# A change to a kernel

A Trainium2 kernel in Tile for eight cores. Each change is traced through the code before it is run; then its result is given, and at the end why.

## The inputs

From the reference program:

~~~python
kernel_name = 'mk_conv_preact_d2_conv_nhwc96_ab3936'
~~~

The reference program's inputs, by name, type and shape, before any split over the cores:

~~~text
x: bfloat16 [16, 64, 64, 96]
L0_conv_W1: bfloat16 [384, 96]
L0_conv_b1: bfloat16 [384]
L0_conv_W2: bfloat16 [96, 384]
L0_conv_b2: bfloat16 [96]
L0_conv_coef: bfloat16 [384, 3]
L1_conv_W_in: bfloat16 [384, 96]
L1_conv_conv_w: bfloat16 [192, 3]
L1_conv_conv_b: bfloat16 [192]
L1_conv_W_x: bfloat16 [38, 192]
L1_conv_W_dt: bfloat16 [192, 6]
L1_conv_b_dt: bfloat16 [192]
L1_conv_A_log: bfloat16 [192, 16]
L1_conv_D: bfloat16 [192]
L1_conv_W_out: bfloat16 [96, 192]
~~~

## The kernel

This version passes the check below. Lines that stand in the diff are not repeated here, as marked.

~~~python
import numpy as np
import concourse.bass as bass
import concourse.tile as tile
from concourse import mybir
BF = mybir.dt.bfloat16
F32 = mybir.dt.float32
AF = mybir.ActivationFunctionType
OP = mybir.AluOpType
H = W = 64
C = 96
L = H * W
HID = 384
NH, NW = 97, 98
NWH = NW // 2
DI, NS, DTR = 192, 16, 6
KP = 512
NCH = L // (2 * KP)
WCOL = L // 2 + 4
def input_shard_spec():
    return {"x": (("core_a", "core_b", "hbm"), None, None, None)}
def _up(n):
    k = np.arange(-32, 33)
    a = 2 * np.pi * (np.arange(n)[:, None] / n - np.arange(64)[None, :] / 64)
    return np.cos(a[:, :, None] * k).sum(-1) / 64
def _down(n):
    k = np.arange(-32, 33)
    r = np.where(np.abs(k) == 32, 0.5, 1.0)
    a = 2 * np.pi * (np.arange(64)[:, None] / 64 - np.arange(n)[None, :] / n)
    return (np.cos(a[:, :, None] * k) * r).sum(-1) / n
def _tables():
    cols, parts = {}, []
    def put(name, a):
        t = np.zeros((128, a.shape[1]), np.float32)
        t[: a.shape[0]] = a
        cols[name] = (sum(p.shape[1] for p in parts), a.shape[1])
        parts.append(t)
    p = np.arange(128)
    put("ident", np.eye(128))
    put("uw", _up(NW).T)
    uh = _up(NH).T
    put("uh0", np.concatenate([uh, 0 * uh]))
# ... lines 42 to 48 stand in the diff
    nc = tc.nc
    V, S, G, PE, SP = nc.vector, nc.scalar, nc.gpsimd, nc.tensor, nc.sync
    tab, cols = _tables()
    tabd = nc.inline_tensor(tab)
    gm = np.kron(np.eye(32), np.full((3, 3), 1.0 / 3)).astype(np.float32)
    gmd = nc.inline_tensor(gm)
    from contextlib import ExitStack
    with ExitStack() as es:
        const = es.enter_context(tc.sbuf_pool(name="const", bufs=1))
        big = es.enter_context(tc.sbuf_pool(name="big", bufs=1))
        wk = es.enter_context(tc.sbuf_pool(name="wk", bufs=2))
        ps = es.enter_context(tc.psum_pool(name="ps", bufs=1))
        dram = es.enter_context(tc.tile_pool(name="dram", bufs=1, space=bass.MemoryType.DRAM))
        nbuf = {"A": 2, "B": 2, "Y": 2, "M": 2}
        def bank(tag, name="bk"):
            return ps.tile([128, 512], F32, name=name + tag, tag=tag, bufs=nbuf[tag])
        class Cyc:
            def __init__(self, tags):
                self.tags, self.i = tags, 0
# ... lines 68 to 79 stand in the diff
        gmt = const.tile([C, C], F32, name="gmt")
        SP.dma_start(out=gmt[:], in_=gmd[:, :])
        def T(name):
            o, n = cols[name]
            return tb[:, o : o + n]
        ident = T("ident")
        raw = big.tile([128, 2, WCOL], BF, name="raw", tag="dl1_1")
        rawf = raw[:].rearrange("p a b -> p (a b)")
        used = [0]
        def ld(parts, dims, src, eng=None, p0=0):
            n = int(np.prod(dims))
            v = rawf[p0 : p0 + parts, used[0] : used[0] + n]
            used[0] += n
            if len(dims) > 1:
                v = v.rearrange("p (a b) -> p a b", b=dims[-1])
            (eng or SP).dma_start(out=v, in_=src)
            return v
        coef = ld(128, [3, 3], ins["L0_conv_coef"].rearrange("(t p) c -> p t c", p=128), S)
        W1 = ld(128, [3, C], ins["L0_conv_W1"].rearrange("(t p) c -> p t c", p=128), S)
        W2 = ld(C, [HID], ins["L0_conv_W2"][:, :], S)
        b1c = ld(128, [3], ins["L0_conv_b1"].rearrange("(t p) -> p t", p=128), S)
        b1r = const.tile([C + 1, HID], BF, name="b1r")
        S.dma_start(out=b1r[C : C + 1, :], in_=ins["L0_conv_b1"][None, :])
        b2c = ld(C, [1], ins["L0_conv_b2"][:, None], S)
        Win = ld(96, [4, C], ins["L1_conv_W_in"].rearrange("(t p) c -> p t c", p=96))
        cw = ld(96, [2, 3], ins["L1_conv_conv_w"].rearrange("(t p) c -> p t c", p=96))
        Wx = ld(38, [DI], ins["L1_conv_W_x"][:, :])
        Wdt = ld(96, [2, DTR], ins["L1_conv_W_dt"].rearrange("(t p) c -> p t c", p=96))
        Wout = ld(C, [DI], ins["L1_conv_W_out"][:, :])
        def ldvec(name, src, n):
            t = const.tile([128, 2, n], BF, name=name + "b")
            SP.dma_start(out=t[:, 0, :], in_=src[0:128])
            SP.dma_start(out=t[0:64, 1, :], in_=src[128:192])
            SP.dma_start(out=t[64:128, 1, :], in_=src[128:192])
            f = const.tile([128, 2, n], F32, name=name)
            V.tensor_copy(f[:], t[:])
            return f
        convb = ldvec("convb", ins["L1_conv_conv_b"][:, None], 1)
        bdt = ldvec("bdt", ins["L1_conv_b_dt"][:, None], 1)
        Dv = ldvec("Dv", ins["L1_conv_D"][:, None], 1)
        Al = ldvec("Al", ins["L1_conv_A_log"], NS)
        cyc = Cyc(["M", "A", "M", "A", "A", "B"])
        def tr(out, in_, n_in, scale=None):
            t = cyc()
            f = in_.shape[-1]
            PE.matmul(t[0:f, 0:n_in], in_, ident[0:n_in, 0:n_in], start=True, stop=True)
            V.tensor_copy(out, t[0:f, 0:n_in])
        coff = const.tile([128, 3, 3], F32, name="coff")
        V.tensor_copy(coff[:], coef[:])
        b1f = const.tile([128, 3], F32, name="b1f")
        V.tensor_copy(b1f[:], b1c[:])
        b2f = const.tile([C, 1], F32, name="b2f")
        V.tensor_copy(b2f[:], b2c[:])
        w1T = const.tile([C, HID], BF, name="w1T")
        w2T = const.tile([128, 3, C], BF, name="w2T")
        w2c1 = const.tile([128, 3, C], BF, name="w2c1")
        w2c2 = const.tile([128, 3, C], BF, name="w2c2")
        for t in range(3):
            tr(w1T[:, t * 128 : (t + 1) * 128], W1[:, t, :], 128)
            tr(w2T[:, t, :], W2[:, t * 128 : (t + 1) * 128], C)
            V.tensor_scalar(w2c1[:, t, :], w2T[:, t, :], coff[:, t, 1:2], None, OP.mult)
            V.tensor_scalar(w2c2[:, t, :], w2T[:, t, :], coff[:, t, 2:3], None, OP.mult)
        v0 = const.tile([128, 3], BF, name="v0")
        v0f = const.tile([128, 3], F32, name="v0f")
        V.tensor_tensor(v0f[:], coff[:, :, 1], b1f[:], OP.mult)
        V.tensor_tensor(v0[:], v0f[:], coff[:, :, 0], OP.add)
        pm = cyc()
        for t in range(3):
            PE.matmul(pm[0:C, 0:C], W1[:, t, :], w2c1[:, t, :], start=(t == 0), stop=(t == 2))
        Mt = const.tile([C, C], BF, name="Mt")
        V.tensor_copy(Mt[:], pm[0:C, 0:C])
        pm = cyc()
        for t in range(3):
# ... lines 153 to 158 stand in the diff
        WzT = const.tile([C, DI], BF, name="WzT")
        for t in range(2):
            for k in range(3):
                wsc = wk.tile([96, C], BF, name="wsc")
                V.tensor_scalar(wsc[:], Win[:, t, :], cwf[:, t, k : k + 1], None, OP.mult)
                tr(WcT[:, k, t * 96 : (t + 1) * 96], wsc[:], 96)
            tr(WzT[:, t * 96 : (t + 1) * 96], Win[:, 2 + t, :], 96)
        WdtT = const.tile([DTR, DI], BF, name="WdtT")
        for t in range(2):
            tr(WdtT[:, t * 96 : (t + 1) * 96], Wdt[:, t, :], 96)
        def both(out, lhs_of, rhs):
            n = rhs.shape[-1]
            t = cyc()
            PE.matmul(t[:, 0:n], lhs_of(0, 128), rhs, start=True, stop=True)
            V.tensor_copy(out[:, 0, :], t[:, 0:n])
            t = cyc()
            PE.matmul(t[0:64, 0:n], lhs_of(128, 192), rhs, start=True, stop=True)
            PE.matmul(t[64:128, 0:n], lhs_of(128, 192), rhs, start=True, stop=True)
            V.tensor_copy(out[:, 1, :], t[:, 0:n])
        Wd = const.tile([128, 2, DI], BF, name="Wd")
        both(Wd, lambda a, b: Wx[0:DTR, a:b], WdtT[:, :])
        def phases(src, n, name):
            t = const.tile([128, 2, n], BF, name=name)
            V.memset(t[:], 0.0)
            for ph in range(2):
                r = slice(64 * ph, 64 * ph + 64)
                V.tensor_copy(t[r, ph, :], src[r, 1, :])
            return t
        WdP = phases(Wd, DI, "WdP")
        WxT = const.tile([128, 2, 38], BF, name="WxT")
        both(WxT, lambda a, b: Wx[:, a:b], ident[0:38, 0:38])
        WoT = const.tile([128, 2, C], BF, name="WoT")
        both(WoT, lambda a, b: Wout[:, a:b], ident[0:C, 0:C])
        WoP = phases(WoT, C, "WoP")
        WB = const.tile([128, 2, 128], BF, name="WB")
        WC = const.tile([128, 2, 128], BF, name="WC")
        for i, (dst, o) in enumerate(((WB, DTR), (WC, DTR + NS))):
            for h in range(2):
                V.tensor_copy(dst[:, h, :].rearrange("p (a n) -> p a n", n=NS), WxT[:, h, None, o : o + NS].to_broadcast([128, 8, NS]))
        WBP, WCP = phases(WB, 128, "WBP"), phases(WC, 128, "WCP")
        Ae = const.tile([128, 2, NS], F32, name="Ae")
        S.activation(Ae[:], Al[:], AF.Exp)
        Aneg = const.tile([128, 2, NS], BF, name="Aneg")
        V.tensor_scalar(Aneg[:], Ae[:], -1.0, None, OP.mult)
        selA = const.tile([128, 2, 128, NS], BF, name="selA")
        for h in range(2):
# ... lines 205 to 345 stand in the diff
                return (c * KP + 1) if ph == 0 else (c * KP + 2)
# ... lines 347 to 408 stand in the diff
                    t = bank("M")
                    PE.matmul(t[:, :], Wt[:, 0, :], a1["xc"][:, ph, sl], start=True, stop=False)
# ... lines 411 to 426 stand in the diff
                S.copy(Bt[:, 1, :], bc(WB, WBP, 1, sh)[:, :])
                S.copy(Ct[:, 0, :], bc(WC, WCP, 0, sh)[:, :])
                S.copy(Ct[:, 1, :], bc(WC, WCP, 1, sh)[:, :])
                cb = wk.tile([128, KP], BF, name="cb", bufs=1)
                V.tensor_tensor(cb[:], Ct[:, 0, :], bc(WB, WBP, 0, sh)[:, :], OP.mult)
                if c == NCH - 1:
# ... lines 433 to 444 stand in the diff
                    if part == 0:
                        pY = [bank("Y"), bank("Y")]
                        PE.matmul(pY[0][:, :], dD[:, 0, :], a1["xc"][:, 0, sh], start=True, stop=False, skip_group_check=True)
# ... lines 448 to 453 stand in the diff
                    for g in range(16 if part == 0 else 8):
                        for _once in range(1):
                            gg = g if part == 0 else 16 + g
                            if part == 0:
                                lE = lO = selA[:, 0, 8 * g : 8 * g + 8].rearrange("p d n -> p (d n)")
                                lS, mS = lE, dp1
                                mE, mO = a1["dl"][:, 0, sh], a1["dl"][:, 1, sh]
                                uE = u1[8 * g : 8 * g + 8, 0, :]
                                uO = u1[8 * g : 8 * g + 8, 1, :]
                                yE, yO, iE, iO = pY[0], pY[1], g, g
                            else:
                                lE = selA[:, 1, 8 * g : 8 * g + 8].rearrange("p d n -> p (d n)")
                                lO = selA[:, 1, 64 + 8 * g : 72 + 8 * g].rearrange("p d n -> p (d n)")
                                lS, mS = selP[:, 8 * g : 8 * g + 8].rearrange("p d n -> p (d n)"), dp2
                                mE = mO = a2["dl"][:, sh]
                                uE, uO = u2[8 * g : 8 * g + 8, :], u2[64 + 8 * g : 72 + 8 * g, :]
                                yE, yO, iE, iO = pY[0], pY[0], g, 8 + g
                            ub = wk.tile([128, 2, KP], BF, name="ub", bufs=3)
                            SP.dma_start(out=ub[:, 0, :], in_=uE[:, None, uul].to_broadcast([8, 16, KP]))
                            SP.dma_start(out=ub[:, 1, :], in_=uO[:, None, usl].to_broadcast([8, 16, KP]))
                            tE = bank("A")
                            PE.matmul(tE[:, :], lE, mE, start=True, stop=True)
                            aE = wk.tile([128, KP], BF, name="aE")
                            S.activation(aE[:], tE[:, :], AF.Exp)
                            tO = bank("A")
                            PE.matmul(tO[:, :], lO, mO, start=True, stop=True)
                            aO = wk.tile([128, KP], BF, name="aO")
                            S.activation(aO[:], tO[:, :], AF.Exp)
                            tS = bank("A")
                            PE.matmul(tS[:, :], lS, mS[:], start=True, stop=True)
                            aS = wk.tile([128, KP], F32, name="aS")
                            S.activation(aS[:], tS[:, :], AF.Exp)
                            bb = wk.tile([128, 2, KP], BF, name="bb")
                            V.tensor_tensor(bb[:], ub[:], Bt[:], OP.mult)
                            m = wk.tile([128, KP], BF, name="m")
                            V.tensor_tensor(m[:], aO[:], bb[:, 0, :], OP.mult)
                            pB = bank("B")
                            PE.matmul(pB[:, :], ident, bb[:, 1, :], start=True, stop=False)
                            PE.matmul(pB[:, :], ident, m[:], start=False, stop=True)
                            hh = wk.tile([128, KP], BF, name="hh")
                            V.tensor_tensor_scan(hh[:], aS[:], pB[:, :], 0.0 if c == 0 else hc[:, gg : gg + 1], OP.mult, OP.add)
                            if c < NCH - 1:
                                G.tensor_copy(hc[:, gg : gg + 1], hh[:, KP - 1 : KP])
                            ca = wk.tile([128, KP], BF, name="ca")
                            G.tensor_tensor(ca[:], Ct[:, 0, :], aE[:], OP.mult)
                            q1 = wk.tile([128, KP], BF, name="q1")
                            G.tensor_tensor(q1[:], Ct[:, 1, :], hh[:], OP.mult)
# ... lines 501 to 508 stand in the diff
                            V.tensor_tensor(yg1[:, ph, :], pY[ph][:, :], a1["z"][:, ph, sh], OP.mult)
                    else:
                        V.tensor_tensor(yg2[:], pY[0][:, :], a2["z"][:, sh], OP.mult)
                ob = wk.tile([128, 8, C], BF, name="ob")
                obv = ob[:].rearrange("p (q two) c -> p q two c", two=2)
                for ph in (1, 0):
                    t = bank("M")
                    for q in range(4):
                        o = t[:, q * C : (q + 1) * C]
                        x0 = 2 * k0 + 2 + 2 * q - ph
                        PE.matmul(o, yg1[:, ph, q::4], WoT[:, 0, :], start=True, stop=False)
                        PE.matmul(o, yg2[:, q::4], WoP[:, ph, :], start=False, stop=False)
                        PE.matmul(o, x1[:, x0 : x0 + 1017 : 8], ident[0:C, 0:C], start=False, stop=True)
                    S.copy(obv[:, :, 1 - ph, :], t[:, 0 : 4 * C].rearrange("p (q c) -> p q c", c=C))
# ... lines 523 to 558 stand in the diff
~~~

## The check

Each version is built for the chip and then run in the instruction-level simulator with its race detector on. The run must end, and the outputs must be finite and agree with the reference within bounds. A version can fail by a data race, a semaphore race, a deadlock, NaN or inf, wrong values, a read of memory that it has not written, or a refusal by the build. The simulator fills memory that was never written with NaN and refuses most reads of bytes that still belong to an earlier tile. Tile gives a tile its slot at its first write; tiles of one tag take their slots in the order in which the code first writes them, while other ready work may be reordered; a deadlock over slots is found when the kernel is built. The race detector takes semaphore waits and drains, with what follows from them, as order. Queue order serves between TensorE's matmuls and transposes, except in the row-tile case below; on another engine it does not order a compute instruction's write after an earlier compute instruction's read, whatever the distance. It also counts as data races, when nothing orders them, two engines on one PSUM bank and 32-partition quadrant, reads included; two matmuls from different row tiles of one tiling mode into one bank and quadrant; and two Pool instructions in which different Q7 cores both read or both write the same 16 partitions, the cores being counted from each operand's start partition. A wait on an engine's compute instruction covers its earlier compute instructions. Most reads of SBUF or PSUM bytes last written under another tensor's name are refused, padding included.

## Change 1, to the kernel above

~~~diff
--- before.py
+++ after.py
@@ -42,7 +42,9 @@
     put("uh1", np.concatenate([0 * uh, uh]))
     put("dh", _down(NH).T)
     put("dw", _down(NW).T)
-    put("s8", (np.arange(8)[None, :] == p[:, None] // 16).astype(np.float32))
+    s8 = np.zeros((128, 248))
+    s8[:, 120:128] = np.arange(8)[None, :] == p[:, None] // 16
+    put("s8", s8)
     put("eighth", np.full((128, 128), 0.125))
     return np.concatenate(parts, 1).astype(np.float32), cols
 def kernel(tc, ins, outs):
@@ -68,12 +70,12 @@
             def __call__(self):
                 self.i += 1
                 return bank(self.tags[self.i % len(self.tags)])
-        xw = {}
+        xws = {}
         def load_x(b):
-            t = big.tile([64, 64, C], BF, name="xw%d" % b, tag="xP")
+            t = big.tile([64, 64, C], BF, name="xw%d" % b, tag="Y")
             for q in range(4):
                 SP.dma_start(out=t[:, q * 16 : (q + 1) * 16, :], in_=ins["x"][b, q * 16 : (q + 1) * 16].rearrange("h w c -> w h c"))
-            xw[b] = t
+            xws[b] = t
         load_x(0)
         tb = const.tile([128, tab.shape[1]], BF, name="tb")
         G.dma_start(out=tb[:], in_=tabd[:, :])
@@ -153,6 +155,151 @@
             PE.matmul(pm[0:C, 0:1], w2T[:, t, :], v0[:, t : t + 1], start=(t == 0), stop=(t == 2))
         cst0 = const.tile([C, 1], F32, name="cst0")
         V.tensor_tensor(cst0[:], pm[0:C, 0:1], b2f[:], OP.add)
+        mhalf = const.tile([C, 1], F32, name="mhalf")
+        V.memset(mhalf[:], -0.5)
+        def group_norm(st, b, tag):
+            mv = wk.tile([C, 2], F32, name="mv")
+            V.bn_aggr(mv[:], st[:])
+            m2 = wk.tile([C, 2], F32, name="m2")
+            V.tensor_copy(m2[:, 0:1], mv[:, 0:1])
+            V.scalar_tensor_tensor(m2[:, 1:2], mv[:, 0:1], mv[:, 0:1], mv[:, 1:2], OP.mult, OP.add)
+            pg = bank("M")
+            PE.matmul(pg[0:C, 0:2], gmt[:], m2[:], start=True, stop=True)
+            g = wk.tile([C, 2], F32, name="gg")
+            V.tensor_copy(g[:], pg[0:C, 0:2])
+            va = wk.tile([C, 2], F32, name="va")
+            V.tensor_tensor(va[:, 0:1], g[:, 0:1], g[:, 0:1], OP.mult)
+            V.tensor_tensor(va[:, 1:2], g[:, 1:2], va[:, 0:1], OP.subtract)
+            ad = big.tile([C, 2], F32, name="ad%s%d" % (tag, b))
+            V.tensor_scalar(va[:, 0:1], va[:, 1:2], 1e-5, None, OP.add)
+            G.tensor_tensor(ad[:, 0:1], va[:, 0:1], mhalf[:], OP.pow)
+            V.scalar_tensor_tensor(ad[:, 1:2], g[:, 0:1], -1.0, ad[:, 0:1], OP.mult, OP.mult)
+            return ad
+        x1s, xns = {}, {}
+        def evac(i, out, in_):
+            if i % 2 == 0:
+                S.copy(out, in_)
+            else:
+                V.tensor_copy(out, in_)
+        zts = []
+        for i in range(2):
+            z = big.tile([C + 1, 5 * NH], BF, name="zt%d" % i)
+            G.memset(z[C : C + 1, :], 1.0)
+            zts.append(z)
+        def stage0(b, bk, both_ev):
+            ev = (lambda i, o, n: evac(i, o, n)) if both_ev else (lambda i, o, n: S.copy(o, n))
+            xT = big.tile([C, L], BF, name="xT", tag="xT")
+            xwT = big.tile([64, C, H], BF, name="xwT%d" % b, tag="xP")
+            st = wk.tile([C, 8, 6], F32, name="st")
+            for q in range(8):
+                if b not in xws:
+                    load_x(b)
+                xw = xws[b]
+                if q % 2 == 0:
+                    ev(q // 2, xwT[:, :, q * 8 : q * 8 + 16], xw[:, q * 8 : q * 8 + 16, :].rearrange("p h c -> p c h"))
+                t = bk()
+                for h in range(8):
+                    PE.matmul(t[0:C, h * 64 : (h + 1) * 64], xw[:, q * 8 + h, :], ident[0:64, 0:64], start=True, stop=True)
+                ev(q, xT[:, q * 512 : (q + 1) * 512], t[0:C, :])
+                V.bn_stats(st[:, q, :], xT[:, q * 512 : (q + 1) * 512])
+                yield
+            Y = big.tile([128, NWH, C], BF, name="Y", tag="Y")
+            uw = T("uw")
+            for c0 in range(0, C, 10):
+                n = min(10, C - c0)
+                t = bk()
+                for c in range(c0, c0 + n):
+                    for hf in range(2):
+                        PE.matmul(t[64 * hf : 64 * hf + 64, (c - c0) * NWH : (c - c0 + 1) * NWH], xwT[:, c, :], uw[0:64, hf * NWH : (hf + 1) * NWH], start=True, stop=True)
+                ev(c0 // 10, Y[:, :, c0 : c0 + n], t[:, 0 : n * NWH].rearrange("p (c w) -> p w c", w=NWH))
+                yield
+            ad = group_norm(st, b, "g")
+            w1s = big.tile([C + 1, HID], BF, name="w1s%d" % b)
+            V.tensor_scalar(w1s[0:C, :], w1T[:], ad[:, 0:1], None, OP.mult)
+            db = wk.tile([C, 1], BF, name="db")
+            V.tensor_copy(db[:], ad[:, 1:2])
+            t = bk()
+            PE.matmul(t[96:97, 0:HID], db[:], w1T[:], start=True, stop=True)
+            V.tensor_tensor(w1s[C : C + 1, :], t[96:97, 0:HID], b1r[C : C + 1, :], OP.add)
+            Ms = big.tile([C, C], BF, name="Ms%d" % b)
+            V.tensor_scalar(Ms[:], Mt[:], ad[:, 0:1], None, OP.mult)
+            t = bk()
+            PE.matmul(t[0:C, 0:1], Mt[:], db[:], start=True, stop=True)
+            cst = big.tile([C, 1], F32, name="cst%d" % b)
+            V.tensor_tensor(cst[:], t[0:C, 0:1], cst0[:], OP.add)
+            yield
+            P = big.tile([NH, C, NW], BF, name="P", tag="xP")
+            uh = [T("uh0"), T("uh1")]
+            jobs = [(hf, i0) for hf in range(2) for i0 in range(0, NWH, 5)]
+            zs, sqs = {}, {}
+            def up(j):
+                hf, i0 = jobs[j]
+                n = min(5, NWH - i0)
+                t = bk()
+                for i in range(n):
+                    PE.matmul(t[0:C, i * NH : (i + 1) * NH], Y[:, i0 + i, :], uh[hf], start=True, stop=True)
+                Z = zts[j % 2]
+                ev(1, Z[0:C, 0 : n * NH], t[0:C, 0 : n * NH])
+            def one(j):
+                n = min(5, NWH - jobs[j][1])
+                sqs[j] = sq = wk.tile([128, 3, 5 * NH], BF, name="sq")
+                for ht in range(3):
+                    t = bk()
+                    PE.matmul(t[:, 0 : n * NH], w1s[:, ht * 128 : (ht + 1) * 128], zts[j % 2][:, 0 : n * NH], start=True, stop=True)
+                    S.activation(sq[:, ht, 0 : n * NH], t[:, 0 : n * NH], AF.Square)
+            def two(j):
+                hf, i0 = jobs[j]
+                n = min(5, NWH - i0)
+                sq = sqs.pop(j)
+                t = bk()
+                for i in range(n):
+                    for ht in range(3):
+                        PE.matmul(t[0:NH, i * C : (i + 1) * C], sq[:, ht, i * NH : (i + 1) * NH], w2c2[:, ht, :], start=(ht == 0), stop=(ht == 2))
+                w0 = hf * NWH + i0
+                ev(1, P[:, :, w0 : w0 + n], t[0:NH, 0 : n * C].rearrange("p (w c) -> p c w", c=C))
+            for j in range(len(jobs) + 2):
+                if j < len(jobs):
+                    up(j)
+                    yield
+                if 1 <= j <= len(jobs):
+                    one(j - 1)
+                    yield
+                if j >= 2:
+                    two(j - 2)
+                    yield
+            R = big.tile([NW, H, C], BF, name="R", tag="Y")
+            dh = T("dh")
+            for c0 in range(0, C, 8):
+                t = bk()
+                for c in range(8):
+                    PE.matmul(t[0:NW, c * 64 : (c + 1) * 64], P[:, c0 + c, :], dh[0:NH, :], start=True, stop=True)
+                ev(c0 // 8, R[:, :, c0 : c0 + 8], t[0:NW, :].rearrange("p (c h) -> p h c", h=H))
+                yield
+            x1 = big.tile([C, L + 8], BF, name="x1_%d" % b)
+            st = wk.tile([C, 8, 6], F32, name="st")
+            dw = T("dw")
+            for q in range(8):
+                t = bk()
+                sl = slice(q * 512, (q + 1) * 512)
+                PE.matmul(t[0:C, :], ident[0:C, 0:C], xT[:, sl], start=True, stop=False)
+                PE.matmul(t[0:C, :], Ms[:], xT[:, sl], start=False, stop=False)
+                for h in range(8):
+                    PE.matmul(t[0:C, h * 64 : (h + 1) * 64], R[:, q * 8 + h, :], dw[0:NW, :], start=False, stop=(h == 7))
+                S.activation(x1[:, sl], t[0:C, :], AF.Identity, bias=cst[:])
+                V.bn_stats(st[:, q, :], x1[:, sl])
+                yield
+            V.tensor_copy(x1[:, L : L + 1], x1[:, 0:1])
+            ad = group_norm(st, b, "h")
+            xn = big.tile([C, L + 2], BF, name="xn", tag="xT")
+            V.memset(xn[:, 0:2], 0.0)
+            V.tensor_scalar(xn[:, 2 : L + 2], x1[:, 0:L], ad[:, 0:1], ad[:, 1:2], OP.mult, OP.add)
+            x1s[b], xns[b] = x1, xn
+            yield
+        wide = Cyc(["M", "A", "B", "M", "A", "Y", "B", "Y"])
+        narrow = Cyc(["M"])
+        s8 = T("s8")
+        for _ in stage0(0, wide, True):
+            pass
         cwf = const.tile([96, 2, 3], F32, name="cwf")
         V.tensor_copy(cwf[:], cw[:])
         WcT = const.tile([C, 3, DI], BF, name="WcT")
@@ -205,141 +352,16 @@
             V.tensor_tensor(selA[:, h], ident[:, :, None].to_broadcast([128, 128, NS]), Aneg[:, h, None, :].to_broadcast([128, 128, NS]), OP.mult)
         selP = const.tile([128, 64, NS], BF, name="selP")
         V.tensor_tensor(selP[:], selA[:, 1, 0:64], selA[:, 1, 64:128], OP.add)
-        sely = const.tile([128, 16, 128], BF, name="sely")
-        V.memset(sely[:], 0.0)
-        for g in range(16):
-            V.tensor_copy(sely[:, g, 8 * g : 8 * g + 8], T("s8"))
         dD = const.tile([128, 2, 128], BF, name="dD")
         for h in range(2):
             V.tensor_scalar(dD[:, h, :], ident, Dv[:, h, 0:1], None, OP.mult)
-        mhalf = const.tile([C, 1], F32, name="mhalf")
-        V.memset(mhalf[:], -0.5)
-        def group_norm(st, b, tag):
-            mv = wk.tile([C, 2], F32, name="mv")
-            V.bn_aggr(mv[:], st[:])
-            m2 = wk.tile([C, 2], F32, name="m2")
-            V.tensor_copy(m2[:, 0:1], mv[:, 0:1])
-            V.scalar_tensor_tensor(m2[:, 1:2], mv[:, 0:1], mv[:, 0:1], mv[:, 1:2], OP.mult, OP.add)
-            pg = bank("M")
-            PE.matmul(pg[0:C, 0:2], gmt[:], m2[:], start=True, stop=True)
-            g = wk.tile([C, 2], F32, name="gg")
-            V.tensor_copy(g[:], pg[0:C, 0:2])
-            va = wk.tile([C, 2], F32, name="va")
-            V.tensor_tensor(va[:, 0:1], g[:, 0:1], g[:, 0:1], OP.mult)
-            V.tensor_tensor(va[:, 1:2], g[:, 1:2], va[:, 0:1], OP.subtract)
-            ad = big.tile([C, 2], F32, name="ad%s%d" % (tag, b))
-            V.tensor_scalar(va[:, 0:1], va[:, 1:2], 1e-5, None, OP.add)
-            G.tensor_tensor(ad[:, 0:1], va[:, 0:1], mhalf[:], OP.pow)
-            V.scalar_tensor_tensor(ad[:, 1:2], g[:, 0:1], -1.0, ad[:, 0:1], OP.mult, OP.mult)
-            return ad
-        x1s, xns = {}, {}
-        def evac(i, out, in_):
-            if i % 2 == 0:
-                S.copy(out, in_)
-            else:
-                V.tensor_copy(out, in_)
-        def stage0(b, bk, both_ev):
-            ev = (lambda i, o, n: evac(i, o, n)) if both_ev else (lambda i, o, n: S.copy(o, n))
-            if b not in xw:
-                load_x(b)
-            xT = big.tile([C, L], BF, name="xT", tag="xT")
-            st = wk.tile([C, 8, 6], F32, name="st")
-            for q in range(8):
-                t = bk()
-                for h in range(8):
-                    PE.matmul(t[0:C, h * 64 : (h + 1) * 64], xw[b][:, q * 8 + h, :], ident[0:64, 0:64], start=True, stop=True)
-                ev(q, xT[:, q * 512 : (q + 1) * 512], t[0:C, :])
-                V.bn_stats(st[:, q, :], xT[:, q * 512 : (q + 1) * 512])
-                yield
-            ad = group_norm(st, b, "g")
-            w1s = big.tile([C + 1, HID], BF, name="w1s%d" % b)
-            V.tensor_scalar(w1s[0:C, :], w1T[:], ad[:, 0:1], None, OP.mult)
-            db = wk.tile([C, 1], BF, name="db")
-            V.tensor_copy(db[:], ad[:, 1:2])
-            t = bk()
-            PE.matmul(t[96:97, 0:HID], db[:], w1T[:], start=True, stop=True)
-            V.tensor_tensor(w1s[C : C + 1, :], t[96:97, 0:HID], b1r[C : C + 1, :], OP.add)
-            Ms = big.tile([C, C], BF, name="Ms%d" % b)
-            V.tensor_scalar(Ms[:], Mt[:], ad[:, 0:1], None, OP.mult)
-            t = bk()
-            PE.matmul(t[0:C, 0:1], Mt[:], db[:], start=True, stop=True)
-            cst = big.tile([C, 1], F32, name="cst%d" % b)
-            V.tensor_tensor(cst[:], t[0:C, 0:1], cst0[:], OP.add)
-            yield
-            Y = big.tile([128, C, NWH], BF, name="Y", tag="Y")
-            uw = T("uw")
-            for c0 in range(0, C, 10):
-                n = min(10, C - c0)
-                t = bk()
-                for c in range(c0, c0 + n):
-                    for hf in range(2):
-                        PE.matmul(t[64 * hf : 64 * hf + 64, (c - c0) * NWH : (c - c0 + 1) * NWH], xw[b][:, :, c], uw[0:64, hf * NWH : (hf + 1) * NWH], start=True, stop=True)
-                ev(c0 // 10, Y[:, c0 : c0 + n, :], t[:, 0 : n * NWH].rearrange("p (c w) -> p c w", w=NWH))
-                yield
-            P = big.tile([NH, NW, C], BF, name="P", tag="xP")
-            uh = [T("uh0"), T("uh1")]
-            for hf in range(2):
-                for i0 in range(0, NWH, 5):
-                    n = min(5, NWH - i0)
-                    t = bk()
-                    for i in range(n):
-                        PE.matmul(t[0:C, i * NH : (i + 1) * NH], Y[:, :, i0 + i], uh[hf], start=True, stop=True)
-                    Z = wk.tile([C + 1, 5 * NH], BF, name="Z")
-                    G.memset(Z[C : C + 1, :], 1.0)
-                    ev(1, Z[0:C, 0 : n * NH], t[0:C, 0 : n * NH])
-                    sq = wk.tile([128, 3, 5 * NH], BF, name="sq")
-                    for ht in range(3):
-                        t = bk()
-                        PE.matmul(t[:, 0 : n * NH], w1s[:, ht * 128 : (ht + 1) * 128], Z[:, 0 : n * NH], start=True, stop=True)
-                        S.activation(sq[:, ht, 0 : n * NH], t[:, 0 : n * NH], AF.Square)
-                    yield
-                    t = bk()
-                    for i in range(n):
-                        for ht in range(3):
-                            PE.matmul(t[0:NH, i * C : (i + 1) * C], sq[:, ht, i * NH : (i + 1) * NH], w2c2[:, ht, :], start=(ht == 0), stop=(ht == 2))
-                    w0 = hf * NWH + i0
-                    ev(1, P[:, w0 : w0 + n, :], t[0:NH, 0 : n * C].rearrange("p (w c) -> p w c", c=C))
-                    yield
-            R = big.tile([NW, C, H], BF, name="R", tag="Y")
-            dh = T("dh")
-            for c0 in range(0, C, 8):
-                t = bk()
-                for c in range(8):
-                    PE.matmul(t[0:NW, c * 64 : (c + 1) * 64], P[:, :, c0 + c], dh[0:NH, :], start=True, stop=True)
-                ev(c0 // 8, R[:, c0 : c0 + 8, :], t[0:NW, :].rearrange("p (c h) -> p c h", h=H))
-                yield
-            x1 = big.tile([C, L + 8], BF, name="x1_%d" % b)
-            st = wk.tile([C, 8, 6], F32, name="st")
-            dw = T("dw")
-            for q in range(8):
-                t = bk()
-                sl = slice(q * 512, (q + 1) * 512)
-                PE.matmul(t[0:C, :], ident[0:C, 0:C], xT[:, sl], start=True, stop=False)
-                PE.matmul(t[0:C, :], Ms[:], xT[:, sl], start=False, stop=False)
-                for h in range(8):
-                    PE.matmul(t[0:C, h * 64 : (h + 1) * 64], R[:, :, q * 8 + h], dw[0:NW, :], start=False, stop=(h == 7))
-                S.activation(x1[:, sl], t[0:C, :], AF.Identity, bias=cst[:])
-                V.bn_stats(st[:, q, :], x1[:, sl])
-                yield
-            V.tensor_copy(x1[:, L : L + 1], x1[:, 0:1])
-            ad = group_norm(st, b, "h")
-            xn = big.tile([C, L + 2], BF, name="xn", tag="xT")
-            V.memset(xn[:, 0:2], 0.0)
-            V.tensor_scalar(xn[:, 2 : L + 2], x1[:, 0:L], ad[:, 0:1], ad[:, 1:2], OP.mult, OP.add)
-            x1s[b], xns[b] = x1, xn
-            yield
         mam = {}
-        def prelude(b, bk, step):
+        def prelude(b, bk, bk3):
             xn = xns[b]
-            if step == 0:
-                a1 = {n: big.tile([128, 2, WCOL], BF, name=n + "1_%d" % b) for n in ("xc", "dl")}
-                a2 = {n: big.tile([128, WCOL], BF, name=n + "2_%d" % b) for n in ("xc", "dl")}
-                mam[b] = (a1, a2)
-            else:
-                a1, a2 = mam[b]
-                a1["z"] = big.tile([128, 2, WCOL], BF, name="z1_%d" % b, tag="z1")
-                a2["z"] = big.tile([128, WCOL], BF, name="z2_%d" % b, tag="z2")
-            for n in ("xc", "dl") if step == 0 else ():
+            a1 = {n: big.tile([128, 2, WCOL], BF, name=n + "1_%d" % b) for n in ("xc", "dl")}
+            a2 = {n: big.tile([128, WCOL], BF, name=n + "2_%d" % b) for n in ("xc", "dl")}
+            mam[b] = (a1, a2)
+            for n in ("xc", "dl"):
                 V.memset(a1[n][:, :, 0:2], 0.0)
                 V.memset(a2[n][:, 0:2], 0.0)
             def off(ph, c):
@@ -347,62 +369,72 @@
             def mv(ph, c, k):
                 s = 2 * c * KP + ph + k
                 return xn[:, s : s + 2 * KP - 1 : 2]
-            def silu(dst1, dst2, wts, bias):
-                for c in range(NCH):
-                    n = len(wts)
-                    t = [bk(), bk()]
+            def grouped(acts, mm):
+                f = acts[0]()
+                tc.add_manual_dep(f.ins, mm.ins.name, mybir.DependencyInfo(mybir.DependencyClass.Sync, mybir.DependencyReason.DATA), reason="one table load")
+                for g in acts[1:]:
+                    g()
+            def act(dst, src, fn, bias):
+                return lambda: S.activation(dst, src, fn, **({"bias": bias} if bias is not None else {}))
+            def acts_of(n, fn, c, t, t2, bias):
+                r = []
+                for ph in range(2):
+                    o = off(ph, c)
+                    r.append(act(a1[n][:, ph, o : o + KP], t[ph][:, :], fn, bias[:, 0, :] if bias is not None else None))
+                for ph in range(2):
+                    o = off(ph, c)
+                    q = slice(64 * ph, 64 * ph + 64)
+                    r.append(act(a2[n][q, o : o + KP], t2[q, :], fn, bias[q, 1, :] if bias is not None else None))
+                return r
+            def silu(n, wts, bias, c):
+                k_ = len(wts)
+                t = [bk(), bk()]
+                for ph in range(2):
+                    for i, (w, k) in enumerate(wts):
+                        PE.matmul(t[ph][:, :], w[:, 0:128], mv(ph, c, k), start=(i == 0), stop=(i == k_ - 1))
+                t2 = bk3()
+                for i, (w, k) in enumerate(wts):
                     for ph in range(2):
-                        for i, (w, k) in enumerate(wts):
-                            PE.matmul(t[ph][:, :], w[:, 0:128], mv(ph, c, k), start=(i == 0), stop=(i == n - 1))
-                    for ph in range(2):
-                        o = off(ph, c)
-                        S.activation(dst1[:, ph, o : o + KP], t[ph][:, :], AF.Silu, **({"bias": bias[:, 0, :]} if bias is not None else {}))
-                    t2 = bk()
-                    for i, (w, k) in enumerate(wts):
-                        for ph in range(2):
-                            PE.matmul(t2[64 * ph : 64 * ph + 64, :], w[:, 128:192], mv(ph, c, k), start=(i == 0), stop=(i == n - 1), skip_group_check=True)
-                    for ph in range(2):
-                        o = off(ph, c)
-                        r = slice(64 * ph, 64 * ph + 64)
-                        S.activation(dst2[r, o : o + KP], t2[r, :], AF.Silu, **({"bias": bias[r, 1, :]} if bias is not None else {}))
-                    yield
+                        mm = PE.matmul(t2[64 * ph : 64 * ph + 64, :], w[:, 128:192], mv(ph, c, k), start=(i == 0), stop=(i == k_ - 1), skip_group_check=True)
+                grouped(acts_of(n, AF.Silu, c, t, t2, bias), mm)
             def wrap(n):
                 V.tensor_copy(a1[n][:, 0, L // 2 + 1 : L // 2 + 2], a1[n][:, 0, 1:2])
                 V.tensor_copy(a2[n][0:64, L // 2 + 1 : L // 2 + 2], a2[n][0:64, 1:2])
-            if step == 1:
-                yield from silu(a1["z"], a2["z"], [(WzT[:, :], 2)], None)
-                wrap("z")
-                return
-            yield from silu(a1["xc"], a2["xc"], [(WcT[:, k, :], k) for k in range(3)], convb)
-            wrap("xc")
-            for c in range(NCH):
+            def xc(c):
+                silu("xc", [(WcT[:, k, :], k) for k in range(3)], convb, c)
+                if c == 0:
+                    wrap("xc")
+            def z(c):
+                silu("z", [(WzT[:, :], 2)], None, c)
+                if c == 0:
+                    wrap("z")
+            def dl(c):
                 t = [bk(), bk()]
                 for ph in range(2):
                     o = off(ph, c)
                     PE.matmul(t[ph][:, :], Wd[:, 0, 0:128], a1["xc"][:, ph, o : o + KP], start=True, stop=False)
                     PE.matmul(t[ph][:, :], WdP[:, ph, 0:128], a2["xc"][:, c * KP + 1 + ph : c * KP + 1 + ph + KP], start=False, stop=True)
-                for ph in range(2):
-                    o = off(ph, c)
-                    S.activation(a1["dl"][:, ph, o : o + KP], t[ph][:, :], AF.Softplus, bias=bdt[:, 0, :])
-                t2 = bk()
+                t2 = bk3()
                 for ph in range(2):
                     o = off(ph, c)
                     PE.matmul(t2[64 * ph : 64 * ph + 64, :], Wd[:, 0, 128:192], a1["xc"][:, ph, o : o + KP], start=True, stop=False, skip_group_check=True)
                 for ph in range(2):
-                    PE.matmul(t2[64 * ph : 64 * ph + 64, :], WdP[:, ph, 128:192], a2["xc"][:, c * KP + 1 + ph : c * KP + 1 + ph + KP], start=False, stop=True, skip_group_check=True)
-                for ph in range(2):
-                    o = off(ph, c)
-                    r = slice(64 * ph, 64 * ph + 64)
-                    S.activation(a2["dl"][r, o : o + KP], t2[r, :], AF.Softplus, bias=bdt[r, 1, :])
-                yield
-            wrap("dl")
-            yield
+                    mm = PE.matmul(t2[64 * ph : 64 * ph + 64, :], WdP[:, ph, 128:192], a2["xc"][:, c * KP + 1 + ph : c * KP + 1 + ph + KP], start=False, stop=True, skip_group_check=True)
+                grouped(acts_of("dl", AF.Softplus, c, t, t2, bdt), mm)
+                if c == 0:
+                    wrap("dl")
+            return {"xc": xc, "dl": dl, "z": z}
+        dir2s = [big.tile([128, KP], BF, name="dir2_%d" % i) for i in range(2)]
+        for t in dir2s:
+            G.memset(t[64:128, :], 0.0)
         hcs = {b: big.tile([128, 24], F32, name="hc%d" % b) for b in range(2)}
         def mamba(b):
             a1, a2 = mam[b]
             x1 = x1s[b]
             hc = hcs[b]
-            for c in range(NCH):
+            preps = {}
+            usl, uul = slice(2, KP + 2), slice(1, KP + 1)
+            def prep(c):
                 k0 = c * KP
                 sh, un = slice(k0 + 2, k0 + 2 + KP), slice(k0 + 1, k0 + 1 + KP)
                 def bc(Wt, WtP, ph, sl):
@@ -411,16 +443,15 @@
                     PE.matmul(t[:, :], WtP[:, ph, :], a2["xc"][:, sl], start=False, stop=True)
                     return t
                 u1 = wk.tile([128, 2, KP + 2], BF, name="u1")
-                u2 = wk.tile([128, KP + 2], BF, name="u2", bufs=1)
+                u2 = wk.tile([128, KP + 2], BF, name="u2")
                 sl = slice(k0, k0 + KP + 2)
                 V.tensor_tensor(u1[:], a1["dl"][:, :, sl], a1["xc"][:, :, sl], OP.mult)
                 V.tensor_tensor(u2[:], a2["dl"][:, sl], a2["xc"][:, sl], OP.mult)
-                dp2 = wk.tile([128, KP], BF, name="dp2", bufs=1)
+                dp2 = wk.tile([128, KP], BF, name="dp2")
                 V.tensor_copy(dp2[0:64, :], a2["dl"][0:64, un])
                 V.tensor_copy(dp2[64:128, :], a2["dl"][64:128, sh])
-                dp1 = wk.tile([128, KP], BF, name="dp1", bufs=1)
+                dp1 = wk.tile([128, KP], BF, name="dp1")
                 G.tensor_tensor(dp1[:], a1["dl"][:, 0, un], a1["dl"][:, 1, sh], OP.add)
-                usl, uul = slice(2, KP + 2), slice(1, KP + 1)
                 Bt = wk.tile([128, 2, KP], BF, name="Bt")
                 Ct = wk.tile([128, 2, KP], BF, name="Ct")
                 S.copy(Bt[:, 0, :], bc(WB, WBP, 0, un)[:, :])
@@ -433,12 +464,16 @@
                     V.memset(Ct[:, 0, KP - 1 : KP], 0.0)
                 pS = bank("M")
                 PE.matmul(pS[:, :], T("eighth"), cb[:], start=True, stop=True)
-                dir1 = wk.tile([128, KP], BF, name="dir1", bufs=1)
-                dir2 = wk.tile([128, KP], BF, name="dir2", bufs=1)
-                G.memset(dir2[64:128, :], 0.0)
+                dir1 = wk.tile([128, KP], BF, name="dir1")
+                dir2 = dir2s[c % 2]
                 V.tensor_tensor(dir1[:], u1[:, 0, usl], pS[:, :], OP.mult)
                 V.tensor_tensor(dir2[0:64, :], u2[0:64, usl], pS[0:64, :], OP.mult)
-                yield
+                preps[c] = (u1, u2, dp1, dp2, Bt, Ct, dir1, dir2)
+            prep(0)
+            for c in range(NCH):
+                k0 = c * KP
+                sh, un = slice(k0 + 2, k0 + 2 + KP), slice(k0 + 1, k0 + 1 + KP)
+                u1, u2, dp1, dp2, Bt, Ct, dir1, dir2 = preps.pop(c)
                 yg1 = wk.tile([128, 2, KP], BF, name="yg1", bufs=1)
                 yg2 = wk.tile([128, KP], BF, name="yg2", bufs=1)
                 for part in range(2):
@@ -448,6 +483,8 @@
                         PE.matmul(pY[0][:, :], ident, dir1[:], start=False, stop=False, skip_group_check=True)
                         PE.matmul(pY[1][:, :], dD[:, 0, :], a1["xc"][:, 1, sh], start=True, stop=False, skip_group_check=True)
                     else:
+                        if c < NCH - 1:
+                            prep(c + 1)
                         pY = [bank("Y")]
                         PE.matmul(pY[0][:, :], dD[:, 1, :], a2["xc"][:, sh], start=True, stop=False, skip_group_check=True)
                         PE.matmul(pY[0][:, :], ident, dir2[:], start=False, stop=False, skip_group_check=True)
@@ -501,8 +538,8 @@
                             q0 = wk.tile([128, KP], BF, name="q0")
                             V.tensor_tensor(q0[:], ca[:], hh[:], OP.mult)
                             last = g == (15 if part == 0 else 7)
-                            PE.matmul(yE[:, :], sely[:, iE, :], q0[:], start=False, stop=last and part == 0, skip_group_check=True)
-                            PE.matmul(yO[:, :], sely[:, iO, :], q1[:], start=False, stop=last, skip_group_check=True)
+                            PE.matmul(yE[:, :], s8[:, 120 - 8 * iE : 248 - 8 * iE], q0[:], start=False, stop=last and part == 0, skip_group_check=True)
+                            PE.matmul(yO[:, :], s8[:, 120 - 8 * iO : 248 - 8 * iO], q1[:], start=False, stop=last, skip_group_check=True)
                             yield
                     if part == 0:
                         for ph in range(2):
@@ -523,36 +560,86 @@
                 gather(b, c, ob)
                 yield
         out_flat = outs[0].rearrange("(r two) h w c -> r two (h w c)", two=2)
+        stores = []
         def gather(b, c, ob):
-            every = dram.tile([8, 128, 8 * C], BF, name="every%d_%d" % (b, c))
+            t0 = 2 * c * KP + 1
+            n = 8 * C
+            final = b == 1 and c == NCH - 1
+            if final:
+                every = big.tile([128, 8, n], BF, name="every", tag="xP")
+                pat = "R p f -> S p R f"
+                slot = lambda r: every[:, r, :]
+            else:
+                every = dram.tile([8, 128, n], BF, name="every%d_%d" % (b, c))
+                pat = "R p f -> S R p f"
+                slot = lambda r: every[r]
             with tc.collective(replica_groups=[list(range(8))], shared_outs=[every[:]], sems=1) as cc:
                 (recv,) = cc.sems
-                cc.remote_dma_broadcast_einops(every[:], ob[:].rearrange("p i c -> p (i c)"), remote_sem=recv, repeat="R p f -> S R p f")
+                cc.remote_dma_broadcast_einops(every[:], ob[:].rearrange("p i c -> p (i c)"), remote_sem=recv, repeat=pat)
                 cc.wait_inc(recv, 16, acquire=[every[:]])
-            t0 = 2 * c * KP + 1
-            if c < NCH - 1:
-                SP.dma_start(out=out_flat[:, b, t0 * C : (t0 + 2 * KP) * C].rearrange("r (p f) -> r p f", p=128), in_=every[:])
+            def store(r):
+                if c < NCH - 1:
+                    SP.dma_start(out=out_flat[r, b, t0 * C : (t0 + 2 * KP) * C].rearrange("(p f) -> p f", p=128), in_=slot(r))
+                else:
+                    SP.dma_start(out=out_flat[r, b, t0 * C : t0 * C + 127 * n].rearrange("(p f) -> p f", p=127), in_=slot(r)[0:127])
+                    SP.dma_start(out=out_flat[r : r + 1, b, t0 * C + 127 * n : L * C], in_=slot(r)[127:128, 0 : 7 * C])
+                    SP.dma_start(out=out_flat[r : r + 1, b, 0:C], in_=slot(r)[127:128, 7 * C : n])
+            def last():
+                SP.dma_start(out=out_flat[:, b, t0 * C : t0 * C + 127 * n].rearrange("r (p f) -> p r f", p=127), in_=every[0:127])
+                S.dma_start(out=out_flat[:, b, t0 * C + 127 * n : L * C][None], in_=every[127:128, :, 0 : 7 * C])
+                S.dma_start(out=out_flat[:, b, 0:C][None], in_=every[127:128, :, 7 * C : n])
+            if final:
+                last()
             else:
-                n = 8 * C
-                SP.dma_start(out=out_flat[:, b, t0 * C : t0 * C + 127 * n].rearrange("r (p f) -> r p f", p=127), in_=every[:, 0:127])
-                SP.dma_start(out=out_flat[:, b, t0 * C + 127 * n : L * C], in_=every[:, 127, 0 : 7 * C])
-                SP.dma_start(out=out_flat[:, b, 0:C], in_=every[:, 127, 7 * C : n])
-        wide = Cyc(["M", "A", "B", "M", "A", "Y", "B", "Y"])
-        narrow = Cyc(["M"])
-        for _ in stage0(0, wide, True):
-            pass
-        for _ in prelude(0, wide, 0):
-            pass
-        for _ in prelude(0, wide, 1):
-            pass
-        def nxt():
+                stores.append([5])
+                stores.extend((store, r) for r in range(8))
+        def step_store():
+            if stores:
+                if isinstance(stores[0], list):
+                    stores[0][0] -= 1
+                    if stores[0][0] == 0:
+                        stores.pop(0)
+                else:
+                    f, r = stores.pop(0)
+                    f(r)
+        tags3 = lambda: bank("A")
+        mk = prelude(0, wide, wide)
+        for c in range(NCH):
+            mk["xc"](c)
+        for c in range(NCH):
+            mk["dl"](c)
+        def zalloc(b):
+            a1, a2 = mam[b]
+            a1["z"] = big.tile([128, 2, WCOL], BF, name="z1_%d" % b, tag="z1")
+            a2["z"] = big.tile([128, WCOL], BF, name="z2_%d" % b, tag="z2")
+        zalloc(0)
+        for c in range(NCH):
+            mk["z"](c)
+        mk1 = {}
+        def first():
             yield from stage0(1, narrow, False)
-            yield from prelude(1, narrow, 0)
-        other = nxt()
+            mk1.update(prelude(1, narrow, tags3))
+            for n in ("xc", "dl"):
+                for c in range(2):
+                    mk1[n](c)
+                    for _ in range(4):
+                        yield
+        NP = 8 + 10 + 1 + 60 + 12 + 8 + 1 + 16
+        other = first()
+        done = 0
         for i, _ in enumerate(mamba(0)):
-            next(other, None)
+            step_store()
+            while done < NP * (i + 1) / 90:
+                next(other, None)
+                done += 1
         for _ in other:
             pass
-        zz = prelude(1, narrow, 1)
+        zalloc(1)
+        todo = {1: ("z", 0), 6: ("xc", 2), 10: ("xc", 3), 14: ("dl", 2), 18: ("dl", 3), 26: ("z", 1), 38: ("z", 2), 50: ("z", 3)}
         for i, _ in enumerate(mamba(1)):
-            next(zz, None)
+            step_store()
+            if i in todo:
+                n, c = todo[i]
+                mk1[n](c)
+        while stores:
+            step_store()
~~~

### Trace

1. Inventory, in diff order.
 - `s8` table: 8 columns become 248.
 - `load_x`: tag "xP" becomes "Y", and the dict becomes `xws`.
 - `group_norm`, `evac` and `stage0` move ahead of the Mamba weight preparation. New are `zts` (two tiles with a ones row), `xwT` (tag "xP"), transposed layouts for Y, P and R, and a skewed up/one/two pipeline.
 - `sely` is removed, and windows of `s8` replace it.
 - `prelude` returns per-chunk closures `xc`, `dl`, `z`; `grouped` adds manual dependencies; the third bank comes from `bk3`.
 - `dir2s` are persistent. `prep(c+1)` is hoisted into part 1, and u2, dp1, dp2, dir1 get two buffers.
 - `gather`: the final chunk lands in an SBUF tile `every` (tag "xP"); other stores are deferred.
 - Driver: batch 1 runs `xc` and `dl` for chunks 0 and 1 inside `first()`. The rest come from `todo` during `mamba(1)`.

2. `s8`: the window `s8[:, 120 - 8 * iE : 248 - 8 * iE]` has 128 columns. Window column j maps to table column 120-8i+j, nonzero for j from 8i to 8i+7. For i=0 the slice is 120:248; for i=7 it is 64:192; for i=15 it is 0:128. All lie inside 248 columns and match the old `sely[:, g, 8g:8g+8]`.

3. Tags "Y" and "xP". The "Y" order is xw0, Y0, R0, xw1, Y1, R1; the "xP" order is xwT0, P0, xwT1, P1, `every`. Could Y0 need its slot while xw0 is still wanted? The last xw reads are the transposes and the copies at q=6 and 7, ahead of Y's first write. The upsampling matmuls read `xwT[:, c, :]`, not xw. The copies at q=0,2,4,6 cover h 0:16, 16:32, 32:48, 48:64, so xwT is whole. No slot cycle appears.

4. Layouts. Y `[128, 49, 96]` is filled by `p (c w) -> p w c` and read as `Y[:, i0 + i, :]`, that is [128, 96]. P `[97, 96, 98]` is read as `P[:, c0 + c, :]`, [97, 98], giving 98 output rows. R `[98, 64, 96]` is read as `R[:, q * 8 + h, :]`, [98, 96] against `dw[0:NW]`. Shapes agree, and each bank holds at most 512 columns.

5. Pipeline: at j=0 only up(0); at j=1 up(1) and one(0); at j=2 up(2) rewrites zts[0], which one(0) read earlier in the code; then one(1), two(0). At j=20 one(19), two(18); at j=21 two(19). At most two `sq` tiles live at once, against two buffers. The ones row at partition 96 is written once by Pool and never overwritten, because `ev` touches only `Z[0:C]`.

6. `raw` shares tag "dl1_1" with batch 1's delta tile. Its readers are the weight preparation, all coded before `prelude(1, ...)`. That closes it.

7. PSUM in `grouped`: the first activation waits for the last matmul of t2, so t[0] and t2 are held together, and t[1] may be held with them. For batch 1 these are two "M" banks and one "A" bank. None of those matmuls needs a fourth bank, so the group can complete. For batch 0 any three consecutive entries of `wide` fit two banks per tag.

8. `dl` in the driver order. It reads `a2["xc"][:, c * KP + 1 + ph : c * KP + 1 + ph + KP]` on all 128 partitions, while `off` puts phase 0 (partitions 0-63) at columns c*512+1 onward and phase 1 (partitions 64-127) at c*512+2 onward. For ph=1 the slice is c*512+2 through c*512+513. On partitions 0-63, column c*512+513 is the first column of chunk c+1. Who has written it by then?
 - Batch 0: the driver runs `mk["xc"](c)` for c=0..3 before any `dl`. For c=0, column 513 comes from xc(1); for c=3, column 2049 comes from `wrap("xc")`, already run at c=0. Closed for batch 0.
 - Batch 1: `for n in ("xc", "dl"): for c in range(2)` runs xc(0), xc(1), dl(0), dl(1). dl(0) needs column 513, which xc(1) wrote. dl(1) with ph=1 reads columns 514 through 1025.

9. Writers of column 1025, partitions 0-63, of tile `xc2_1` before that read. `V.memset(a2[n][:, 0:2], 0.0)` covers 0-1. xc(0) phase 0 covers 1-512 and xc(1) covers 513-1024. The wrap covers 2049. Column 1025 is written only by xc(2), whose phase 0 offset is 1025. That call is `6: ("xc", 2)` in `todo`, coded in `mamba(1)`, after `first()` has finished dl(1). The later write therefore becomes a write after the read and cannot supply it.

10. Do the zero weights of `WdP[:, 1, :]` on rows 0-63 excuse it? The moving operand still contains those rows: all 128 partitions are contracted, as the Trainium skill's TensorE page describes in computing `lhsT.T @ rhs`. The never-written value is NaN, and zero times NaN is NaN. Column 511 of t[1], and of t2's upper half, would be poisoned and would pass through Softplus into `dl`. The tile has its own name, with no earlier occupant shown, so those bytes are unwritten.

11. Remaining places. `prep(1)` of batch 1 reads `dl` columns 512 through 1025; dl(2) runs at i=14, before the sixteenth part-0 yield ends, so phase 0 column 1025 is there. `dir2s` rows 64-127 are zeroed once and only rows 0-63 rewritten. z columns 2-2049 are covered by four chunks and the wrap. The SBUF `every` follows P1 in the tag; that collective lies much later in the run. The total space is left open.

12. Weighing: the unwritten column read by dl(1) of batch 1 occurs on every schedule and precedes all of `mamba(1)`. The other places closed or come later. The forecast is a read of memory never written, with NaN as its visible trace.

Verdict before the run: it reads memory that it has not written, or goes out of bounds (chance of passing: 6 in 100).

### Result

The version read memory that it had not written, or went out of bounds.

~~~text
concourse.bass_interp.WorkerFailure: Worker process crashed during simulation: 1 (exit code 1), 2 (exit code 1), 3 (exit code 1), 4 (exit code 1), 5 (exit code 1), 6 (exit code 1), 7 (exit code 1), 8 (exit code 1)
Worker 1 raised RuntimeError: Attempt to read data for sbuf tensor xc2_1_5826 (id: 949) accessed memory that's partially uninitialized
(The other workers' errors are in this exception's `raised`, and on stderr.)
~~~

## Trying a fix

Steps 8 and 9 found it: `xc2_1` is the message's tensor, column 1025 the bytes dl(1) reads unwritten. `prep(0)` needs dl(1), so xc(2) must join `first()`. Same slip: `yg1` after i=15 reads z column 513, which z(1) writes only at i=26.

~~~diff
--- before.py
+++ after.py
@@ -621,9 +621,9 @@
             mk1.update(prelude(1, narrow, tags3))
             for n in ("xc", "dl"):
-                for c in range(2):
+                for c in range(3 if n == "xc" else 2):
                     mk1[n](c)
                     for _ in range(4):
                         yield
-        NP = 8 + 10 + 1 + 60 + 12 + 8 + 1 + 16
+        NP = 8 + 10 + 1 + 60 + 12 + 8 + 1 + 20
         other = first()
         done = 0
@@ -636,5 +636,5 @@
             pass
         zalloc(1)
-        todo = {1: ("z", 0), 6: ("xc", 2), 10: ("xc", 3), 14: ("dl", 2), 18: ("dl", 3), 26: ("z", 1), 38: ("z", 2), 50: ("z", 3)}
+        todo = {1: ("z", 0), 6: ("z", 1), 10: ("xc", 3), 14: ("dl", 2), 18: ("dl", 3), 38: ("z", 2), 50: ("z", 3)}
         for i, _ in enumerate(mamba(1)):
             step_store()
~~~

xc(2) now writes column 1025 before dl(1), and z(1) precedes the read after i=15; z(2) at 38 and z(3) at 50 precede the reads after 40 and 65. No tile is added. The 120 steps of `first()` are still drained. Moved bank groups could disturb slot order, and the SBUF `every` collective and deferred stores were perhaps never reached. Passing is somewhat likelier than not. Chance of passing: 66 in 100.

The patched version passed the check.

The run confirms that the patch cures both late writes; it tested no hunk alone and used no chip. It gives up deferring xc(2) into `mamba(1)`, and z(1) moves from i=26 to i=6. "so xc(2) must join `first()`" is too strong: xc(2) and then dl(1) could also be called between `for _ in other` and `mamba(1)`. The `NP` line only sets the pace, since `other` is drained anyway.

## Why change 1 failed

The deciding rule comes from the message and the check: a read must find its bytes written, and a writer coded after the read cannot supply them. The arithmetic comes from the code. Before the change, step 0 of `prelude` ran `silu` for all four `xc` chunks and the wrap ahead of any `dl` chunk. Batch 0 still does so.

For z the rule is the same: the shifted slice `sh` of chunk c takes its last phase 0 column from z(c+1), or for chunk 3 from the wrap, and that writer has to be coded before `yg1` of chunk c. Before the change, `next(zz, None)` drew one z chunk per yield of `mamba(1)`, so all four were coded by i=3, ahead of the first `yg1`.

On a chip (not run) the unwritten `xc` bytes meet zero rows of `WdP[:, 1, :]`: finite leftovers would vanish, while NaN or inf patterns might not. For z no zero weight stands in between: `yg1` multiplies by the column directly.

The trace in hindsight. Steps 8 to 10 decided the first fault. Step 11 is false where it closes z: "z columns 2-2049 are covered by four chunks and the wrap" ignores time. `yg2`, after i=23, reads the late column on partitions 0-63 too, beside `yg1`. The first run stopped before this second fault; the patched version moves z(1) to `6: ("z", 1)`. Whether the space sum fits was left open by step 11; the first run, having been built, settles it. Step 12 is false in "with NaN as its visible trace": the simulator stopped at the read itself, and no NaN was seen. Its "The other places closed or come later" repeats the slip over z as far as it counts z as closed.

To carry over. When a per-chunk producer and consumer are rescheduled, compute the last column each consumer call reads on each partition half and check that its writer is coded earlier. A one-column shift past the end of its own chunk makes the consumer of chunk c need the producer of chunk c+1, or for the last chunk the wrap, and coverage by all chunks together proves nothing about time.
